# A change to a kernel

A Trainium2 kernel in Tile for eight cores. Each change is traced through the code before it is run; then its result is given, and at the end why.

## The inputs

From the reference program:

~~~python
kernel_name = 'mk_seq_postln_d1_jaxref_r8_1ad984'
~~~

The reference program's inputs, by name, type and shape, before any split over the cores:

~~~text
L0_attn_x: bfloat16 [8, 512, 256]
L0_attn_Wq: bfloat16 [256, 256]
L0_attn_Wk: bfloat16 [64, 256]
L0_attn_Wv: bfloat16 [64, 256]
L0_attn_Wo: bfloat16 [256, 256]
L0_ffn_w_gate: bfloat16 [256, 1024]
L0_ffn_w_up: bfloat16 [256, 1024]
L0_ffn_w_down: bfloat16 [1024, 256]
~~~

## The kernel

This version passes the check below.

~~~python
import numpy as np
import ml_dtypes
import concourse.bass as bass
import concourse.tile as tile
from concourse import mybir
BF = mybir.dt.bfloat16
F32 = mybir.dt.float32
A = mybir.AluOpType
F = mybir.ActivationFunctionType
SCALE = 8.0 ** -0.5
EPS = 1e-5
S, D, H, G = 512, 256, 32, 8
SETS = [(0, 0), (0, 1), (0, 2), (1, 0), (1, 1), (1, 2), (2, 0), (2, 1)]
BLOCKS = [(0, 128), (128, 128), (256, 128), (384, 128)]
def input_shard_spec():
    return {"L0_attn_x": (("core_a", "core_b", "hbm"), None, None)}
def _consts():
    ident = np.eye(128, dtype=np.float32)
    pq = np.zeros((128, 256), np.float32)
    for i in range(3):
        for r in range(4):
            for d in range(8):
                rho, col = 32 * i + 8 * r + d, 32 * r + 8 * i + d
                pq[rho, col] = 1.0
                e, sgn = (d - 4, 1.0) if d >= 4 else (d + 4, -1.0)
                pq[32 * i + 8 * r + e, 128 + col] = sgn
    pkv = np.zeros((128, 192), np.float32)
    for g in range(G):
        for d in range(8):
            c = 8 * g + d
            pkv[c, c] = 1.0
            e, sgn = (d - 4, 1.0) if d >= 4 else (d + 4, -1.0)
            pkv[8 * g + e, 64 + c] = sgn
            pkv[64 + c, 128 + c] = 1.0
    sel = np.zeros((128, 8, 128), np.float32)
    ones = np.zeros((128, 24), np.float32)
    par_of = (np.arange(128) // 32) % 2
    ones[:, 16] = par_of == 0
    ones[:, 17] = par_of == 1
    for s, (t, i) in enumerate(SETS):
        for r in range(4):
            for d in range(8):
                sel[8 * s + d, s, 32 * r + 8 * i + d] = 1.0
                sel[64 + 8 * s + d, s, 32 * r + 8 * i + d] = 1.0
            ones[32 * r + 24 + i, 2 * s + r % 2] = 1.0
            ones[32 * r + 27 + i, 2 * s + r % 2] = 1.0
    inv = 1.0 / 10000.0 ** (np.arange(0, 8, 2, dtype=np.float32) / 8)
    fr = np.einsum("i,j->ij", np.arange(S, dtype=np.float32), inv.astype(np.float32))
    emb = np.concatenate([fr, fr], -1)
    cos = np.tile(np.cos(emb).T, (16, 1))
    sin = np.tile(np.sin(emb).T, (16, 1))
    kcs = np.concatenate([cos[:64], sin[64:]], 0)
    return ident, pq, pkv, ones, cos, sin, kcs, sel
def kernel(tc, ins, outs):
    nc = tc.nc
    out = outs[0]
    x = ins["L0_attn_x"]
    ident, pq, pkv, ones, cos, sin, kcs, sel = _consts()
    bf = ml_dtypes.bfloat16
    cat = lambda *ps: np.ascontiguousarray(np.concatenate(ps, 1))
    c_a = nc.inline_tensor(cat(ident, pkv).astype(bf), name="c_a")
    c_b = nc.inline_tensor(cat(kcs).astype(bf), name="c_b")
    c_c = nc.inline_tensor(cat(pq, cos[:, :128], sin[:, :128], sel[:, 0, :]).astype(bf), name="c_c")
    c_d = nc.inline_tensor(cat(cos[:, 128:], sin[:, 128:]).astype(bf), name="c_d")
    c_e = nc.inline_tensor(np.ascontiguousarray(sel[:, 1:].reshape(128, 896)).astype(bf), name="c_e")
    c_f = nc.inline_tensor(np.ascontiguousarray(ones), name="c_f")
    import contextlib
    with contextlib.ExitStack() as es:
        cp = es.enter_context(tc.tile_pool(name="const", bufs=1))
        wp = es.enter_context(tc.tile_pool(name="work", bufs=2))
        pp = es.enter_context(tc.tile_pool(name="probs", bufs=4))
        psS = es.enter_context(tc.tile_pool(name="psS", bufs=2, space=bass.MemoryType.PSUM))
        psM = es.enter_context(tc.tile_pool(name="psM", bufs=2, space=bass.MemoryType.PSUM))
        psF = es.enter_context(tc.tile_pool(name="psF", bufs=1, space=bass.MemoryType.PSUM))
        es.enter_context(tc.manual_schedule(engines={mybir.EngineType.PE, mybir.EngineType.Activation, mybir.EngineType.DVE, mybir.EngineType.Pool}))
        ca = cp.tile([128, 320], BF, name="ca")
        kcst = cp.tile([128, S], BF, name="kcst")
        cc_ = cp.tile([128, 640], BF, name="cc_")
        trig = cp.tile([128, 2, 384], BF, name="trig")
        selt = cp.tile([128, 7, 128], BF, name="selt")
        onesf = cp.tile([128, 24], F32, name="onesf")
        xs = cp.tile([128, 4, D], BF, name="xs")
        wq = cp.tile([96, 3, D], BF, name="wq")
        wkv = cp.tile([128, D], BF, name="wkv")
        wo = cp.tile([128, 2, D], BF, name="wo")
        wg = cp.tile([128, 2, 1024], BF, name="wg")
        wu = cp.tile([128, 2, 1024], BF, name="wu")
        wd = cp.tile([128, 2, 4, D], BF, name="wd")
        xv = x[0, :, :].rearrange("(t p) d -> p t d", p=128)
        nc.scalar.dma_start(out=ca[:], in_=c_a[:, :])
        nc.sync.dma_start(out=wkv[:64, :], in_=ins["L0_attn_Wk"][:, :])
        nc.sync.dma_start(out=wkv[64:, :], in_=ins["L0_attn_Wv"][:, :])
        nc.scalar.dma_start(out=xs[:, 0:2, :], in_=xv[:, 0:2, :])
        nc.sync.dma_start(out=xs[:, 2:4, :], in_=xv[:, 2:4, :])
        nc.scalar.dma_start(out=kcst[:], in_=c_b[:, :])
        nc.sync.dma_start(out=wq[:, 0:2, :], in_=ins["L0_attn_Wq"][0:192, :].rearrange("(t p) d -> p t d", p=96))
        nc.sync.dma_start(out=cc_[:], in_=c_c[:, :])
        nc.sync.dma_start(out=onesf[:], in_=c_f[:, :])
        nc.sync.dma_start(out=wq[:64, 2, :], in_=ins["L0_attn_Wq"][192:256, :])
        nc.sync.dma_start(out=selt[:], in_=c_e[:, :].rearrange("p (a s) -> p a s", a=7))
        nc.sync.dma_start(out=trig[:], in_=c_d[:, :].rearrange("p (a s) -> p a s", a=2))
        nc.sync.dma_start(out=wo[:], in_=ins["L0_attn_Wo"][:, :].rearrange("(t p) d -> p t d", p=128))
        nc.sync.dma_start(out=wg[:], in_=ins["L0_ffn_w_gate"][:, :].rearrange("(t p) i -> p t i", p=128))
        nc.sync.dma_start(out=wu[:], in_=ins["L0_ffn_w_up"][:, :].rearrange("(t p) i -> p t i", p=128))
        nc.sync.dma_start(out=wd[:], in_=ins["L0_ffn_w_down"][:, :].rearrange("(h j r) n -> j h r n", h=2, r=4))
        idt = ca[:, 0:128]
        pkvt = ca[:, 128:320]
        pqt = cc_[:, 0:256]
        trig0 = cc_[:, 256:512].rearrange("p (a s) -> p a s", a=2)
        sel0 = cc_[:, 512:640]
        zero = cp.tile([128, 512], BF, name="zero")
        nc.vector.memset(zero[:], 0.0)
        mhalf = cp.tile([128, 1], F32, name="mhalf")
        nc.gpsimd.memset(mhalf[:], -0.5)
        xT = cp.tile([128, 2, S], BF, name="xT")
        wqT = cp.tile([128, 3, 2, 256], BF, name="wqT")
        wkvT = cp.tile([128, 2, 192], BF, name="wkvT")
        woT = cp.tile([128, 2, D], BF, name="woT")
        QT = cp.tile([128, 3, S], BF, name="QT")
        KR = cp.tile([128, S], BF, name="KR")
        KF = cp.tile([128, 8, S], BF, name="KF")
        KP = [[cp.tile([128, S], BF, name="KP%d_%d" % (i, j)) for j in range(2)] for i in range(8)]
        V = cp.tile([128, 4, G, 9], BF, name="V")
        nc.gpsimd.memset(V[:, :, :, 8:9], 1.0)
        work = [0.0]
        def mm(o_, l_, r_, start, stop):
            nc.tensor.matmul(o_, l_, r_, start=start, stop=stop)
            n = 1
            for k in r_.shape[1:]:
                n *= k
            work[0] += n * l_.shape[0] / 128.0
        def tr(o_, i_, id_):
            nc.tensor.transpose(o_, i_, id_)
            work[0] += i_.shape[1] * i_.shape[0] / 128.0
        def warm(dst, n):
            nc.tensor.matmul(dst, zero[:, 0:128], zero[:, 0:n], start=True, stop=True)
            work[0] += n
        du = psF.tile([128, 512], F32, name="du", tag="u")
        for _ in range(6):
            warm(du[:], 512)
        pkw = psF.tile([128, 2, 192], F32, name="pkw", tag="g")
        for kt in range(2):
            mm(pkw[:, kt, :], wkv[:, kt * 128:(kt + 1) * 128], pkvt, True, True)
        nc.vector.tensor_copy(wkvT[:], pkw[:])
        pt = [psM.tile([128, 2, 256], BF, name="ptx", tag="om") for _ in range(2)]
        for hf in range(2):
            for tt in range(2):
                for kt in range(2):
                    tr(pt[hf][:, kt, tt * 128:(tt + 1) * 128], xs[:, 2 * hf + tt, kt * 128:(kt + 1) * 128], idt)
        nc.vector.tensor_copy(xT[:, :, 0:256], pt[0][:])
        nc.scalar.copy(xT[:, :, 256:512], pt[1][:])
        scA = psS.tile([128, 1024], F32, name="sc")
        scB = psS.tile([128, 1024], F32, name="sc")
        def wq_t(t, dst):
            n = 96 if t < 2 else 64
            for kt in range(2):
                mm(dst[:, kt * 256:(kt + 1) * 256], wq[:n, t, kt * 128:(kt + 1) * 128], pqt[:n, :], True, True)
        def q_mm(t, c0, cn, da, dr):
            for o_, lo in ((da, 0), (dr, 128)):
                for kt in range(2):
                    mm(o_, wqT[:, t, kt, lo:lo + 128], xT[:, kt, c0:c0 + cn], kt == 0, kt == 1)
        def q_rope(dst, pa, pr, shape, cos_, sin_):
            ta = wp.tile([128, 384], BF, name="ta")
            tb = wp.tile([128, 384], BF, name="tb")
            n = 1
            for k in shape:
                n *= k
            va, vb = ta[:, 0:n], tb[:, 0:n]
            if len(shape) == 2:
                va, vb = (v.rearrange("p (t q) -> p t q", t=shape[0]) for v in (va, vb))
            nc.vector.tensor_tensor(va, pa, cos_, op=A.mult)
            nc.vector.tensor_tensor(vb, pr, sin_, op=A.mult)
            nc.vector.tensor_tensor(dst, va, vb, op=A.add)
        pka = psF.tile([128, 512], F32, name="pka", tag="g")
        for hf in range(2):
            for kt in range(2):
                mm(pka[:, hf * 256:(hf + 1) * 256], wkvT[:, kt, 0:128], xT[:, kt, hf * 256:(hf + 1) * 256], kt == 0, kt == 1)
        for hf in range(2):
            cs = slice(hf * 256, (hf + 1) * 256)
            nc.vector.tensor_tensor(KR[:, cs], pka[:, cs], kcst[:, cs], op=A.mult)
        wq_t(0, scA[:, 0:512])
        nc.scalar.copy(wqT[:, 0].rearrange("p k c -> p (k c)"), scA[:, 0:512])
        wq_t(1, scA[:, 512:1024])
        nc.scalar.copy(wqT[:, 1].rearrange("p k c -> p (k c)"), scA[:, 512:1024])
        pk = psF.tile([128, 512], F32, name="pk", tag="u")
        mm(pk[:], sel0, KR[:], True, True)
        q_mm(0, 0, 128, scB[:, 0:128], scB[:, 128:256])
        wq_t(2, scB[:, 512:1024])
        nc.scalar.activation(KP[0][0][:], pk[:], F.Identity, scale=onesf[:, 16:17], bias=onesf[:, 0:1])
        q_rope(QT[:, 0, 0:128], scB[:, 0:128], scB[:, 128:256], (128,), trig0[:, 0, :], trig0[:, 1, :])
        nc.scalar.copy(wqT[:, 2].rearrange("p k c -> p (k c)"), scB[:, 512:1024])
        nc.vector.tensor_scalar(KP[0][1][:], pk[:], onesf[:, 17:18], onesf[:, 1:2], op0=A.mult, op1=A.add)
        def setup_rest():
            def kp_set(s, tag, engs):
                pk = (psM if tag == "om" else psF).tile([128, 512], F32, name="pk", tag=tag)
                mm(pk[:], selt[:, s - 1, :], KR[:], True, True)
                nc.vector.tensor_copy(KF[:, s, :], pk[:])
                for par in range(2):
                    engs[par].tensor_scalar(KP[s][par][:], KF[:, s, :], onesf[:, 16 + par:17 + par], onesf[:, 2 * s + par:2 * s + par + 1], op0=A.mult, op1=A.add)
            kp_set(1, "u", (nc.vector, nc.vector))
            pv = psM.tile([128, 4, 64], F32, name="pv", tag="om")
            for kt in range(4):
                for k2 in range(2):
                    mm(pv[:, kt, :], xT[:, k2, kt * 128:(kt + 1) * 128], wkvT[:, k2, 128:192], k2 == 0, k2 == 1)
            nc.vector.tensor_copy(V[:, :, :, 0:8], pv[:].rearrange("p k (g d) -> p k g d", g=G))
            yield
            kp_set(2, "om", (nc.vector, nc.gpsimd))
            yield
            kp_set(3, "om", (nc.gpsimd, nc.gpsimd))
            yield
            pa = psF.tile([128, 2, 128], F32, name="pa", tag="g")
            pr = psF.tile([128, 2, 128], F32, name="pr", tag="u")
            for t in (1, 2):
                q_mm(t, 0, 128, pa[:, t - 1, :], pr[:, t - 1, :])
            q_rope(QT[:, 1:3, 0:128], pa[:], pr[:], (2, 128), *(trig0[:, k:k + 1, :].to_broadcast([128, 2, 128]) for k in range(2)))
            yield
            tag = ["g", "u"]
            def rest_q(t):
                pa = psF.tile([128, 384], F32, name="pa", tag="g")
                pr = psF.tile([128, 384], F32, name="pr", tag="u")
                q_mm(t, 128, 384, pa[:], pr[:])
                q_rope(QT[:, t, 128:512], pa[:], pr[:], (384,), trig[:, 0, :], trig[:, 1, :])
            for step in (4, 5, "q0", 6, "q1", 7, "q2"):
                if isinstance(step, int):
                    kp_set(step, "om", (nc.gpsimd, nc.gpsimd))
                else:
                    rest_q(int(step[1]))
                yield
            pt = psM.tile([128, 2, D], BF, name="pto", tag="om")
            for kt in range(2):
                for ot in range(2):
                    tr(pt[:, kt, ot * 128:(ot + 1) * 128], wo[:, ot, kt * 128:(kt + 1) * 128], idt)
            nc.vector.tensor_copy(woT[:], pt[:])
        def scores_exp(b0, bn, heads, pad):
            nh = len(heads)
            sc = psS.tile([128, 1024], F32, name="sc")
            scv = sc[:].rearrange("p (h k q) -> p h k q", h=nh, k=4)
            half = nh // 2
            if pad > 0:
                warm(sc[:, 0:pad], pad)
            for kt in range(4):
                for j in range(half):
                    for jj in (j, j + half):
                        s, r = divmod(heads[jj], 4)
                        p = 64 * (r // 2)
                        mm(scv[:, jj, kt, :], KP[s][r % 2][p:p + 64, kt * 128:(kt + 1) * 128],
                           QT[p:p + 64, SETS[s][0], b0:b0 + bn], True, True)
            pr = pp.tile([128, 1024], BF, name="pr")
            nc.scalar.activation(pr[:], sc[:], F.Exp, scale=SCALE)
            return pr[:].rearrange("p (h k q) -> p h k q", h=nh, k=4)
        def av(o, pr, heads, bn):
            for j, h in enumerate(heads):
                for kt in range(4):
                    mm(o[:bn, h, :], pr[:, j, kt, :], V[:, kt, h // 4, :], kt == 0, kt == 3)
        def layernorm(dst, y, bn):
            st = wp.tile([128, 6], F32, name="st")
            mv = wp.tile([128, 2], F32, name="mv")
            ve = wp.tile([128, 1], F32, name="ve")
            rs = wp.tile([128, 1], F32, name="rs")
            nc.vector.bn_stats(st[:bn, :], y)
            nc.vector.bn_aggr(mv[:bn, :], st[:bn, :])
            nc.vector.tensor_scalar(ve[:bn, :], mv[:bn, 1:2], EPS, None, op0=A.add)
            nc.gpsimd.tensor_tensor(rs[:bn, :], ve[:bn, :], mhalf[:bn, :], op=A.pow)
            nc.vector.tensor_scalar(dst, y, mv[:bn, 0:1], rs[:bn, :], op0=A.subtract, op1=A.mult)
        ffn_done = [0]
        def post(bi, o):
            b0, bn = BLOCKS[bi]
            last = bi == len(BLOCKS) - 1
            def gap(n=1):
                for _ in range(n):
                    yield
            rd = wp.tile([128, H], F32, name="rd")
            on = wp.tile([128, H, 8], BF, name="on")
            nc.vector.reciprocal(rd[:bn, :], o[:bn, :, 8])
            nc.vector.tensor_tensor(on[:bn], o[:bn, :, 0:8], rd[:bn, :].unsqueeze(2).to_broadcast([bn, H, 8]), op=A.mult)
            yield from gap(3)
            onf = on[:].rearrange("p h d -> p (h d)")
            pt = psM.tile([128, 2, 128], BF, name="pt2", tag="om")
            for kt in range(2):
                tr(pt[:, kt, :bn], onf[:bn, kt * 128:(kt + 1) * 128], idt[:bn, :bn])
            oT = wp.tile([128, 2, 128], BF, name="oT")
            nc.vector.tensor_copy(oT[:, :, :bn], pt[:, :, :bn])
            yield from gap()
            pw = psM.tile([128, D], F32, name="pwo", tag="om")
            for kt in range(2):
                mm(pw[:bn, :], oT[:, kt, :bn], woT[:, kt, :], kt == 0, kt == 1)
            y = wp.tile([128, D], F32, name="y")
            tt, p0 = divmod(b0, 128)
            nc.vector.tensor_tensor(y[:bn, :], pw[:bn, :], xs[p0:p0 + bn, tt, :], op=A.add)
            x1 = wp.tile([128, D], BF, name="x1", bufs=3)
            layernorm(x1[:bn, :], y[:bn, :], bn)
            yield from gap(3)
            pt = psM.tile([128, 2, 128], BF, name="pt3", tag="om")
            for kt in range(2):
                tr(pt[:, kt, :bn], x1[:bn, kt * 128:(kt + 1) * 128], idt[:bn, :bn])
            x1T = wp.tile([128, 2, 128], BF, name="x1T")
            nc.vector.tensor_copy(x1T[:, :, :bn], pt[:, :, :bn])
            yield from gap()
            hs = []
            def up_half(pool_tile, w, hf, r0):
                for r in (r0, r0 + 1):
                    for kt in range(2):
                        mm(pool_tile[:, r, :bn], w[:, kt, bass.ds(hf * 512 + r, 128, step=4)], x1T[:, kt, :bn], kt == 0, kt == 1)
            while ffn_done[0] < bi:
                yield
            for hf in range(2):
                pg = psF.tile([128, 4, 128], F32, name="pg", tag="g")
                up_half(pg, wg, hf, 0)
                yield from gap()
                up_half(pg, wg, hf, 2)
                yield from gap()
                th = wp.tile([128, 4, 128], F32, name="th")
                nc.scalar.activation(th[:, :, :bn], pg[:, :, :bn], F.Tanh, scale=0.5)
                pu = psF.tile([128, 4, 128], F32, name="pu", tag="u")
                up_half(pu, wu, hf, 0)
                yield from gap()
                up_half(pu, wu, hf, 2)
                g1 = wp.tile([128, 4, 128], F32, name="g1")
                h = wp.tile([128, 4, 128], F32, name="h")
                nc.vector.scalar_tensor_tensor(g1[:, :, :bn], th[:, :, :bn], 1.0, pg[:, :, :bn], op0=A.add, op1=A.mult)
                nc.vector.tensor_tensor(h[:, :, :bn], g1[:, :, :bn], pu[:, :, :bn], op=A.mult)
                yield from gap()
                a = wp.tile([128, 4, 128], F32, name="a")
                nc.vector.tensor_scalar(a[:, :, :bn].bitcast(mybir.dt.int32), h[:, :, :bn].bitcast(mybir.dt.int32), 0x7FFFFFFF, None, op0=A.bitwise_and)
                mx = wp.tile([128, 2, 128], F32, name="mx")
                mn = wp.tile([128, 2, 128], F32, name="mn")
                av_ = a[:].rearrange("p (u v) q -> p u v q", v=2)
                nc.vector.tensor_tensor(mx[:, :, :bn], av_[:, :, 0, :bn], av_[:, :, 1, :bn], op=A.max)
                nc.vector.tensor_tensor(mn[:, :, :bn], av_[:, :, 0, :bn], av_[:, :, 1, :bn], op=A.min)
                lo = wp.tile([128, 128], F32, name="lo")
                hi = wp.tile([128, 128], F32, name="hi")
                th2 = wp.tile([128, 128], F32, name="th2")
                nc.vector.tensor_tensor(lo[:, :bn], mx[:, 0, :bn], mx[:, 1, :bn], op=A.min)
                nc.vector.tensor_tensor(hi[:, :bn], mn[:, 0, :bn], mn[:, 1, :bn], op=A.max)
                nc.vector.tensor_tensor(th2[:, :bn], lo[:, :bn], hi[:, :bn], op=A.max)
                mk = wp.tile([128, 4, 128], BF, name="mk")
                nc.vector.tensor_tensor(mk[:, :, :bn], a[:, :, :bn], th2[:, :bn].unsqueeze(1).to_broadcast([128, 4, bn]), op=A.is_ge)
                hh = wp.tile([128, 4, 128], BF, name="hh", tag="hh", bufs=3)
                nc.gpsimd.tensor_tensor(hh[:, :, :bn], mk[:, :, :bn], h[:, :, :bn], op=A.mult)
                hs.append(hh)
            yield from gap(4)
            pd = psF.tile([128, D], F32, name="pd", tag="g")
            for hf in range(2):
                for r in range(4):
                    mm(pd[:bn, :], hs[hf][:, r, :bn], wd[:, hf, r, :], hf == 0 and r == 0, hf == 1 and r == 3)
                    if r % 2:
                        yield from gap()
            ffn_done[0] += 1
            y2 = wp.tile([128, D], F32, name="y2")
            nc.vector.scalar_tensor_tensor(y2[:bn, :], pd[:bn, :], 0.5, x1[:bn, :], op0=A.mult, op1=A.add)
            ob = wp.tile([128, D], BF, name="ob", tag="ob%d" % bi, bufs=1)
            every = cp.tile([128, 8, D], BF, name="every%d" % bi)
            layernorm(ob[:bn, :], y2[:bn, :], bn)
            with tc.collective(replica_groups=[list(range(8))], shared_outs=[every[:]], sems=1) as cc:
                (recv,) = cc.sems
                cc.remote_dma_broadcast_einops(every[:], ob[:], remote_sem=recv, repeat="R p f -> S p R f")
                cc.wait_inc(recv, 16, acquire=[every[:]])
            nc.sync.dma_start(out=out[:, b0:b0 + bn, :].rearrange("r p f -> p r f"), in_=every[:bn])
            yield
        chunks = []
        for bi, (b0, bn) in enumerate(BLOCKS):
            if bn == 128:
                hl = [[4 * s + par, 4 * s + par + 2] for s in range(8) for par in range(2)]
            else:
                hl = [[4 * s + r for r in range(4)] for s in range(8)]
            for heads in hl:
                chunks.append((bi, b0, bn, heads, heads is hl[-1]))
        LAG = 2
        os_, prs = {}, {}
        active = [setup_rest()]
        def advance():
            for g in reversed(list(active)):
                if next(g, "end") == "end":
                    active.remove(g)
        def do_av(c):
            bi, b0, bn, heads, last = chunks[c]
            if bi not in os_:
                os_[bi] = psM.tile([128, H, 9], F32, name="o", tag="om")
            av(os_[bi], prs.pop(c), heads, bn)
            if last:
                active.append(post(bi, os_[bi]))
        for c, (bi, b0, bn, heads, last) in enumerate(chunks):
            pad = 0 if c == 0 else int(min(512, max(0, 1200 - work[0])))
            work[0] = 0.0
            prs[c] = scores_exp(b0, bn, heads, pad)
            if c >= LAG:
                do_av(c - LAG)
            advance()
        for c in range(len(chunks) - LAG, len(chunks)):
            do_av(c)
        while active:
            advance()
~~~

## The check

Each version is built for the chip and then run in the instruction-level simulator with its race detector on. The run must end, and the outputs must be finite and agree with the reference within bounds. A version can fail by a data race, a semaphore race, a deadlock, NaN or inf, wrong values, a read of memory that it has not written, or a refusal by the build. The simulator fills memory that was never written with NaN and refuses most reads of bytes that still belong to an earlier tile. Tile gives a tile its slot at its first write; tiles of one tag take their slots in the order in which the code first writes them, while other ready work may be reordered; a deadlock over slots is found when the kernel is built.

## Change 1, to the kernel above

~~~diff
--- before.py
+++ after.py
@@ -112,6 +112,8 @@
         nc.vector.memset(zero[:], 0.0)
         mhalf = cp.tile([128, 1], F32, name="mhalf")
         nc.gpsimd.memset(mhalf[:], -0.5)
+        id2 = cp.tile([128, 128], BF, name="id2")
+        nc.gpsimd.tensor_scalar(id2[:], idt, 2.0, None, op0=A.mult)
         xT = cp.tile([128, 2, S], BF, name="xT")
         wqT = cp.tile([128, 3, 2, 256], BF, name="wqT")
         wkvT = cp.tile([128, 2, 192], BF, name="wkvT")
@@ -252,14 +254,14 @@
             for j, h in enumerate(heads):
                 for kt in range(4):
                     mm(o[:bn, h, :], pr[:, j, kt, :], V[:, kt, h // 4, :], kt == 0, kt == 3)
-        def layernorm(dst, y, bn):
+        def layernorm(dst, y, bn, eps):
             st = wp.tile([128, 6], F32, name="st")
             mv = wp.tile([128, 2], F32, name="mv")
             ve = wp.tile([128, 1], F32, name="ve")
             rs = wp.tile([128, 1], F32, name="rs")
             nc.vector.bn_stats(st[:bn, :], y)
             nc.vector.bn_aggr(mv[:bn, :], st[:bn, :])
-            nc.vector.tensor_scalar(ve[:bn, :], mv[:bn, 1:2], EPS, None, op0=A.add)
+            nc.vector.tensor_scalar(ve[:bn, :], mv[:bn, 1:2], eps, None, op0=A.add)
             nc.gpsimd.tensor_tensor(rs[:bn, :], ve[:bn, :], mhalf[:bn, :], op=A.pow)
             nc.vector.tensor_scalar(dst, y, mv[:bn, 0:1], rs[:bn, :], op0=A.subtract, op1=A.mult)
         ffn_done = [0]
@@ -274,6 +276,9 @@
             nc.vector.reciprocal(rd[:bn, :], o[:bn, :, 8])
             nc.vector.tensor_tensor(on[:bn], o[:bn, :, 0:8], rd[:bn, :].unsqueeze(2).to_broadcast([bn, H, 8]), op=A.mult)
             yield from gap(3)
+            pw = psM.tile([128, D], F32, name="pwo", tag="om")
+            for kt in range(2):
+                mm(pw[:bn, kt * 128:(kt + 1) * 128], xT[:, kt, b0:b0 + bn], idt, kt == 0, False)
             onf = on[:].rearrange("p h d -> p (h d)")
             pt = psM.tile([128, 2, 128], BF, name="pt2", tag="om")
             for kt in range(2):
@@ -281,14 +286,10 @@
             oT = wp.tile([128, 2, 128], BF, name="oT")
             nc.vector.tensor_copy(oT[:, :, :bn], pt[:, :, :bn])
             yield from gap()
-            pw = psM.tile([128, D], F32, name="pwo", tag="om")
-            for kt in range(2):
-                mm(pw[:bn, :], oT[:, kt, :bn], woT[:, kt, :], kt == 0, kt == 1)
-            y = wp.tile([128, D], F32, name="y")
-            tt, p0 = divmod(b0, 128)
-            nc.vector.tensor_tensor(y[:bn, :], pw[:bn, :], xs[p0:p0 + bn, tt, :], op=A.add)
+            for kt in range(2):
+                mm(pw[:bn, :], oT[:, kt, :bn], woT[:, kt, :], False, kt == 1)
             x1 = wp.tile([128, D], BF, name="x1", bufs=3)
-            layernorm(x1[:bn, :], y[:bn, :], bn)
+            layernorm(x1[:bn, :], pw[:bn, :], bn, EPS)
             yield from gap(3)
             pt = psM.tile([128, 2, 128], BF, name="pt3", tag="om")
             for kt in range(2):
@@ -319,7 +320,6 @@
                 h = wp.tile([128, 4, 128], F32, name="h")
                 nc.vector.scalar_tensor_tensor(g1[:, :, :bn], th[:, :, :bn], 1.0, pg[:, :, :bn], op0=A.add, op1=A.mult)
                 nc.vector.tensor_tensor(h[:, :, :bn], g1[:, :, :bn], pu[:, :, :bn], op=A.mult)
-                yield from gap()
                 a = wp.tile([128, 4, 128], F32, name="a")
                 nc.vector.tensor_scalar(a[:, :, :bn].bitcast(mybir.dt.int32), h[:, :, :bn].bitcast(mybir.dt.int32), 0x7FFFFFFF, None, op0=A.bitwise_and)
                 mx = wp.tile([128, 2, 128], F32, name="mx")
@@ -338,19 +338,18 @@
                 hh = wp.tile([128, 4, 128], BF, name="hh", tag="hh", bufs=3)
                 nc.gpsimd.tensor_tensor(hh[:, :, :bn], mk[:, :, :bn], h[:, :, :bn], op=A.mult)
                 hs.append(hh)
-            yield from gap(4)
+            yield from gap(3)
             pd = psF.tile([128, D], F32, name="pd", tag="g")
+            for kt in range(2):
+                mm(pd[:bn, kt * 128:(kt + 1) * 128], x1T[:, kt, :bn], id2[:], kt == 0, False)
             for hf in range(2):
                 for r in range(4):
-                    mm(pd[:bn, :], hs[hf][:, r, :bn], wd[:, hf, r, :], hf == 0 and r == 0, hf == 1 and r == 3)
-                    if r % 2:
-                        yield from gap()
+                    mm(pd[:bn, :], hs[hf][:, r, :bn], wd[:, hf, r, :], False, hf == 1 and r == 3)
+                yield from gap()
             ffn_done[0] += 1
-            y2 = wp.tile([128, D], F32, name="y2")
-            nc.vector.scalar_tensor_tensor(y2[:bn, :], pd[:bn, :], 0.5, x1[:bn, :], op0=A.mult, op1=A.add)
             ob = wp.tile([128, D], BF, name="ob", tag="ob%d" % bi, bufs=1)
             every = cp.tile([128, 8, D], BF, name="every%d" % bi)
-            layernorm(ob[:bn, :], y2[:bn, :], bn)
+            layernorm(ob[:bn, :], pd[:bn, :], bn, 4 * EPS)
             with tc.collective(replica_groups=[list(range(8))], shared_outs=[every[:]], sems=1) as cc:
                 (recv,) = cc.sems
                 cc.remote_dma_broadcast_einops(every[:], ob[:], remote_sem=recv, repeat="R p f -> S p R f")
~~~

### Trace

**Step 1. The diff, hunk by hunk.**
- Setup: a new const tile `id2` [128,128] BF, written by `nc.gpsimd.tensor_scalar` from `idt`, a slice of `ca`.
- `layernorm`: takes `eps` as a parameter, used in the `ve` line.
- `post`, early: `pw` (psM, tag "om") moves ahead of `pt2`; two matmuls put x into it from `xT` and `idt`.
- `post`, after `oT`: the old `pw` and the `y` add from `xs` go; two matmuls accumulate with start False; `layernorm` reads `pw` directly.
- FFN loop: one `gap()` per half is removed.
- Down projection: `gap(4)` becomes `gap(3)`; `pd` (psF, tag "g") gets two matmuls from `x1T` and `id2`; the yields go from four to two; `y2` is removed; `layernorm` reads `pd` with `4 * EPS`.

**Step 2. Is `id2` legal and written before use?** It reads `ca[:, 0:128]` in SBUF, loaded by the first `nc.scalar.dma_start`, and writes SBUF. GpSimd has no PSUM operand here. The values 0 and 2 are exact in bf16. Its first reader is the `pd` group, far later, and Tile tracks that dependency. It adds 256 bytes per partition. This closes.

**Step 3. Does the algebra hold?** `xT[:, kt, b0:b0+bn]` has d on partitions and 128 tokens as columns. With `idt` as moving operand the result is tokens by d, in columns `kt*128` to `kt*128+127`, which is x. For the second norm, `pd` becomes 2·x1 + ffn, twice the old `y2`. Its variance is four times as large, and `4 * EPS` compensates, so (2y − 2m)/sqrt(4v + 4·EPS) equals the old result. `x1T` holds the same bf16 values as `x1`. The values agree.

**Step 4. Do the written bits support the partial starts?** For `pw`, the kt=0 matmul has start True over columns 0:128. The Trainium skill's PSUM page states that the first matmul's flag clears bits over the whole 2 KiB bank on the quadrants written, and that a later matmul without it overwrites where the bit is clear. So kt=1, on columns 128:256 with start False, overwrites. The two `oT` matmuls then find all 256 columns set and add. `pt2` transposes in between would clear bits only in their own bank, and live tiles have different banks. `pd` follows the same pattern: two x1 matmuls, then eight over all 256 columns. The arithmetic is sound if the instructions run.

**Step 5. Can VectorE read these PSUM tiles in `layernorm`?** `bn_stats` takes one PSUM tensor of [128,256] F32. The last `tensor_scalar` takes one PSUM tensor and two [P,1] SBUF scalars. The limit of one PSUM tensor input is kept. `ve` and `rs` stay in SBUF, so the GpSimd pow touches no PSUM. Legal.

**Step 6. How many slots does tag "om" have, and who holds them?** The line is `psM = ... tc.tile_pool(name="psM", bufs=2, ...)`. Two slots serve `ptx`, `pv`, the "om" `pk` tiles, `pto`, `o`, `pt2`, `pwo` and `pt3`. The largest is `ptx` and `pk` class, each within one 2 KiB bank; `o` is 32·9·4 = 1152 bytes. psS takes 2 slots of 4 KiB (4 banks), psM 2 banks, psF 2 banks: 8 in all, so no spare bank exists.

First trips: at c=2, `do_av(0)` writes `o` of block 0, which takes one slot until `post(0)` reads it. `setup_rest` cycles its "om" tiles one at a time through the other. It yields at c=0 to 10 and ends with `pto` at c=11, before any `post`. No trouble there.

**Step 7. What happens when block 0 ends?** Each block has 8·2 = 16 chunks, so block 0 is chunks 0 to 15. With LAG 2:
- c=17: `do_av(15)` finishes o(0) and appends `post(0)`. `advance()` runs its `reciprocal` and the `on` multiply, then stops at the first of `gap(3)`. These are the last reads of o(0), so its slot becomes free.
- c=18: `do_av(16)` runs before `advance()`. `bi` is 1 and not in `os_`, so o(1) is created and first written. It takes one slot. `post(0)` moves to its second yield.
- c=19: `do_av(17)` writes more of o(1); third yield.
- c=20: `do_av(18)`; then `post(0)` leaves the gap. It writes `pw` into the remaining slot, and next issues the `pt2` transposes.

**Step 8. Can `pt2` get a slot?** The two holders are o(1) and `pw`.
Does o(1) free itself? Its readers are the `reciprocal` and `on` lines of `post(1)`, appended by `do_av(31)` at c=33. Before those come the `av` matmuls of chunks 19 to 31, which the code issues on PE after the c=20 transposes.
Does `pw` free itself? Its last reader is `layernorm(x1[:bn, :], pw[:bn, :], ...)`, after `mm(pw[:bn, :], oT[:, kt, :bn], ...)`. `oT` comes from `nc.vector.tensor_copy(oT[:, :, :bn], pt[:, :, :bn])`, which reads `pt2`. So `pw` needs `pt2` to have been written.

**Step 9. Could reordering rescue it?** `manual_schedule` names `mybir.EngineType.PE`, so the PE stream stays as written, with the transposes ahead of the later `av` matmuls. Even without relying on that, tiles of one tag are first written in code order, and `pw` cannot be released before `pt2` in any order. Could o(1) finish first under free reordering? The `av` matmuls of chunks 19 onward sit behind the transposes on PE, so no. The old code avoided this: `pt2` was released by the `oT` copy before `pw` was first written, so beside o(1) only one slot was needed at a time. The new code needs three from two.

**Step 10. Remaining places.** Removing the two loop gaps and halving the `pd` yields only shifts code order. `pd` on tag "g" is written after `pg` of half 1, whose last reader is `g1`, on DVE and ahead of it in the code. `x1T` lives until the `pd` group; its tag has two slots in the wp pool, and x1T(bi+2) comes far later than pd(bi). `hh` has `bufs=3`; the `while ffn_done[0] < bi` guard and the position of `ffn_done[0] += 1` after the `pd` matmuls are kept. These close without a new fault.

**Step 11. Weighing.** The arithmetic, operands and bits hold. The cycle is certain: at c=20 the first `pt2` transpose needs an "om" slot while o(1) waits on later PE work and `pw` waits on `pt2`. No schedule permitted by the fixed PE order escapes it, and it is met while slots are assigned at build, before any value is computed. The forecast is a deadlock over the psM slots.

Verdict before the run: it deadlocks (chance of passing: 3 in 100).

### Result

The version deadlocked.

~~~text
concourse.bass_interp.DeadlockException: Deadlock detected!
Tile pt2_732 (needed by I-733, InstMatmult from kernel.py::135) is waiting for a slot of tag 'om' of pool 'psM' (bufs=2); all of that tag's slots are held by o_680, pwo_729.
If the tiles on a line above must be live at the same time, raise bufs= for their tag or give some of them another tag.
Core 0, ins I-734, InstMatmult from kernel.py::135 deadlocked waiting for instruction I-733, InstMatmult from kernel.py::135 to start in instruction I-734
Core 0, ins I-736, InstTensorCopy from kernel.py::287 deadlocked waiting for instruction I-733, InstMatmult from kernel.py::135 to complete in instruction I-736
Core 0, ins I-736, InstTensorCopy from kernel.py::287 deadlocked waiting for instruction I-734, InstMatmult from kernel.py::135 to complete in instruction I-736
Core 0, ins I-738, InstMatmult from kernel.py::129 deadlocked waiting for instruction I-734, InstMatmult from kernel.py::135 to start in instruction I-738
Core 0, ins I-739, InstMatmult from kernel.py::129 deadlocked waiting for instruction I-738, InstMatmult from kernel.py::129 to start in instruction I-739
Core 0, ins I-740, InstMatmult from kernel.py::129 deadlocked waiting for instruction I-738, InstMatmult from kernel.py::129 to start in instruction I-740
Core 0, ins I-741, InstMatmult from kernel.py::129 deadlocked waiting for instruction I-738, InstMatmult from concourse/kernel
~~~

## Trying a fix

Step 8 found this fault. `pt2_732` is the tile without a slot, at I-733; `o_680` and `pwo_729` are block 1's `o` and block 0's `pw`. The repair must release `pt2` before `pw` is first written, since step 6 leaves no spare bank.

~~~diff
--- before.py
+++ after.py
@@ -277,7 +277,4 @@
             nc.vector.tensor_tensor(on[:bn], o[:bn, :, 0:8], rd[:bn, :].unsqueeze(2).to_broadcast([bn, H, 8]), op=A.mult)
             yield from gap(3)
-            pw = psM.tile([128, D], F32, name="pwo", tag="om")
-            for kt in range(2):
-                mm(pw[:bn, kt * 128:(kt + 1) * 128], xT[:, kt, b0:b0 + bn], idt, kt == 0, False)
             onf = on[:].rearrange("p h d -> p (h d)")
             pt = psM.tile([128, 2, 128], BF, name="pt2", tag="om")
@@ -287,4 +284,7 @@
             nc.vector.tensor_copy(oT[:, :, :bn], pt[:, :, :bn])
             yield from gap()
+            pw = psM.tile([128, D], F32, name="pwo", tag="om")
+            for kt in range(2):
+                mm(pw[:bn, kt * 128:(kt + 1) * 128], xT[:, kt, b0:b0 + bn], idt, kt == 0, False)
             for kt in range(2):
                 mm(pw[:bn, :], oT[:, kt, :bn], woT[:, kt, :], False, kt == 1)
~~~

Beside o(1), `pt2`, `pw` and `pt3` now take the other slot in turn: the `oT` copy frees `pt2`, and the norm frees `pw` before `pt3`. No tile is added, so PSUM stays at eight banks. The remaining risk is a fault the deadlock hid: the partial-column starts in `pw` and `pd`, whose second matmul must overwrite where bits are clear, or the direct norm reads. Steps 4 and 5 support both, so passing is likely. Chance of passing: 88 in 100.

The patched version passed the check.

The passing run confirms that the later `pw` ends the slot deadlock and that no second fault shows in the check; the patched version was not run on a chip. The patch cures the fault for the check, and gives up issuing the x matmuls ahead of `pt2`. "The repair must release `pt2`" is too strong: `pw` on psF's tag "u" is another place the code offers, untried. The cut gaps were not tested alone.

## Why change 1 failed

The check says that a tile takes its slot at its first write, and the message shows the slots still held; a slot returns only after its tile's last use, so a tile whose release depends on a still unwritten tile of its tag needs a slot beside it. In the original kernel `pw` was first written after the `oT` copy, so beside the next block's `o` one slot served `pt2`, `pw` and `pt3` in turn.

On a chip. The build stops while the instructions are being ordered, so no program exists and nothing reaches a chip.

The trace in hindsight. The forecast was right, and steps 7 and 8 decided it. The counts hold on recount: 16 chunks per block, `post(0)` at c=17, `post(1)` at c=33, eight PSUM banks in all.

Two statements are false, and neither changes the verdict. Step 6 puts `ptx` among the largest tiles of the tag: [2, 256] in bf16 is 1 KiB per partition, less than the 1152 bytes of `o`, and only the `pk` tiles fill 2 KiB. Step 9 answers its question about free reordering with "so no", but its reason is the fixed PE order: under free reordering `o` could be released first, since its remaining matmuls and reads need no new "om" tile. That fixed order is itself a reading of `manual_schedule`, whose meaning is not printed. The message, with `o_680` still holding its slot, agrees with it.

The trace named no second fault, and the run showed none. The patched version keeps `id2`, the `xT` seed of `pw`, the `pd` seed, `4 * EPS` and the cut gaps, so the verdicts of steps 2 to 5 and 10 that these pass are borne out by the check, together and not one by one.

To carry over. When an accumulation is started earlier, so that its PSUM tile is written before a tile its later matmuls depend on, count the live tiles of that tag at that point, including the next block's accumulator held across iterations, against `bufs`.
